# A change to a kernel

A Trainium2 kernel in raw Bass. Each change is traced through the code before it is run; then its result is given, and at the end why.

## The inputs

The reference program's inputs, by name, type and shape:

~~~text
L0_attn_u: float32 [4, 1024, 256]
L0_attn_in_w: float32 [256, 768]
L0_attn_in_b: float32 [768]
L0_attn_short_w: float32 [768, 3]
L0_attn_short_b: float32 [768]
L0_attn_mlp_w1: float32 [3, 64]
L0_attn_mlp_b1: float32 [64]
L0_attn_mlp_w2: float32 [64, 64]
L0_attn_mlp_b2: float32 [64]
L0_attn_mlp_w3: float32 [64, 64]
L0_attn_mlp_b3: float32 [64]
L0_attn_mlp_wo: float32 [64, 256]
L0_attn_freq: float32 [1, 64]
L0_attn_filt_bias: float32 [256]
L0_attn_out_w: float32 [256, 256]
L0_attn_out_b: float32 [256]
L0_ffn_w1: float32 [1024, 256]
L0_ffn_b1: float32 [1024]
L0_ffn_w2: float32 [256, 1024]
L0_ffn_b2: float32 [256]
L0_c: float32 [4, 256]
L0_wmod: float32 [256, 1536]
L1_attn_Wq: float32 [256, 1024]
L1_attn_Wk: float32 [256, 256]
L1_attn_Wv: float32 [256, 256]
L1_attn_Wo: float32 [1024, 256]
L1_ffn_Wr: float32 [256, 8]
L1_ffn_br: float32 [8]
L1_ffn_W1: float32 [8, 256, 256]
L1_ffn_b1: float32 [8, 256]
L1_ffn_W2: float32 [8, 256, 256]
L1_ffn_b2: float32 [8, 256]
L1_c: float32 [4, 256]
L1_wmod: float32 [256, 1536]
~~~

## The kernel

This version passes the check below. Parts that the changes do not touch are left out, as marked.

~~~python
from contextlib import ExitStack
import numpy as np
import concourse.bass as bass
from concourse import mybir
F32 = mybir.dt.float32
F32R = mybir.dt.float32r
U32 = mybir.dt.uint32
ALU = mybir.AluOpType
ACT = mybir.ActivationFunctionType
AX = mybir.AxisListType.X
P = 128
B, L, D = 4, 1024, 256
NT = L // P
ND = D // P
HALF = 512
NHALF = L // HALF
EPS = 1e-5
S = 256
NB = L // S
ST = S // P
FILT = 64
EMB = 3
INNER = 3 * D
# ... lines 24 to 26 left out
HID = 1024
NH1 = HID // P
HEADS, KV, HD = 16, 4, 64
GQ = HEADS // KV
QCOL, KCOL, VCOL = 0, HEADS * HD, (HEADS + KV) * HD
QKV = (HEADS + 2 * KV) * HD
# ... lines 33 to 57 left out
    return [(w, i) for w, i in rows if w < HEADS]
EXPERTS, TOPK = 8, 2
# ... lines 60 to 66 stand in the diff
        "mod_picked": 2, "conv_done": 6, "vx_done": 2, "y_dve": 7, "prod_done": 3, "re_read": 1, "yv_done": 4,
        "var_done": 8, "hrow_done": 32, "h_lo_done": 16, "g_lo_done": 16, "rope_a": 20, "rope_done_dve": 2,
        "rope_lo": 10, "nm_done": 16, "low_dve": 80, "inverse_done": 16, "oT_done": 16, "top_done": 1,
        "w1_split": 2, "x_done": 1, "tap_made": 1, "edge_done": 6, "gates_mixed": 1, "bias_added": 6, "y_pool": 3,
        "rstd_done": 8, "causal_made": 1, "rope_done": 8, "v_done": 4, "low_pool": 112, "x_loaded": 16,
        "gates_loaded": 16, "first_rows0": 64, "first_cols": 64, "first_rows1": 64, "m_loaded0": 128,
        "q_loaded2": 160, "k_loaded1": 96, "m_loaded1": 128, "rope_stored0": 48, "q2_loaded0": 112,
# ... lines 74 to 79 stand in the diff
ROUND = float(1.5 * 2 ** 23)
def shape_constants():
# ... lines 82 to 99 left out
    rope = np.tile(np.stack([cos.T, sin.T], axis=1), (P // (HD // 2), 1, 1))
    c = lambda a: np.ascontiguousarray(a, dtype=np.float32)
    return {"fwd": c(fwd), "inv": c(inv), "zT": c(z.T), "decay": c(decay), "rope": c(rope)}
def adaln_hyena_binffn_gqa_moe(nc, d, out, gate_scratch, kf_scratch, q_scratch, k_scratch, inverse_scratch, scratch):
    es = ExitStack()
    with es:
        def sb(name, shape, dt=F32, stack=es):
            return stack.enter_context(nc.sbuf_tensor(name, shape, dt))
        def sem(name):
            return es.enter_context(nc.semaphore(name))
# ... lines 110 to 112 left out
        wqkv = sb("wqkv", [P, 2, ND, QKV], F32R)
        wo = sb("wo", [P, HEADS * HD // P, D])
        rope = sb("rope", [P, 2, L])
        mrow = sb("mrow", [P, L])
        wr = sb("wr", [P, 2, ND, EXPERTS], F32R)
# ... lines 118 to 125 left out
        alpha1 = sb("alpha1", [P, NH1])
        rows = sb("rows", [P, 2, D])
        alpha2 = sb("alpha2", [P, D])
        modT = sb("modT", [P, 2, 4, ND, B])
# ... lines 130 to 146 left out
        zT = tmp[0:EMB, :, :, :].rearrange("p a b n -> p (a b n)")
        gabs, gsgn = hfull[0:B, 0, :], hfull[0:B, 1, :]
        with ExitStack() as a:
            in_w = sb("in_w", [P, 2, ND, INNER], F32R, a)
            sgn1 = sb("sgn1", [P, ND, HID], F32R, a)
# ... lines 152 to 154 left out
            with ExitStack() as ak:
                inv = sb("inv", [P, 3 * ST, S], F32, ak)
                Kf = sb("Kf", [P, NB, 3, ST * D], F32, ak)
                with ExitStack() as a0:
                    fwd_old = sb("fwd_old", [P, ST, 2 * S], F32, a0)
                    kern = sb("kern", [P, NT, D], F32, a0)
                    decay = sb("decay", [P, NT, D], F32, a0)
                    w2T = sb("w2T", [P, NH1, D], F32, a0)
                    fw1 = sb("fw1", [EMB, FILT], F32, a0)
                    fw23 = sb("fw23", [FILT, 2, FILT], F32, a0)
                    fwo = sb("fwo", [FILT, D], F32, a0)
                    fb = sb("fb", [FILT, 4], F32, a0)
                    ang = sb("ang", [FILT, L], F32, a0)
                    sine = sb("sine", [FILT, L], F32, a0)
                    wr_raw = sb("wr_raw", [P, ND, EXPERTS], F32, a0)
                    cT = sb("cT", [P, 2, ND, B], F32, a0)
                    grow = sb("grow", [B, 2, 2 * D], F32, a0)
                    ones = sb("ones", [P, P], F32, a0)
                with ExitStack() as a1:
# ... lines 174 to 176 left out
                    vrow = sb("vrow", [P, NT, D], F32, a1)
# ... lines 178 to 183 stand in the diff
                    (1, 3): three(spare[:, 3 * ST * D:]), (2, 2): work[:, 0:3, :]}
# ... lines 185 to 237 left out
        def stored_at(k):
            if k in (0, 2):
                return k_scratch[:, :, k // 2 * HALF:(k // 2 + 1) * HALF]
# ... lines 241 to 256 stand in the diff
                 "m_loaded1", "v_copied",
# ... lines 258 to 261 left out
        for n in names:
# ... lines 263 to 274 stand in the diff
            return at(f"q_loaded{u % QRING}", 32 * (u // QRING + (u % QRING > 0)))
# ... lines 276 to 298 left out
        class Banks:
            def __init__(self):
                self.reset()
            def reset(self):
                self.low, self.batch = 0, 0
                self.at, self.uses, self.frees, self.owner, self.chunk = 0, [0] * 8, [0] * 8, [None] * 8, {}
            def take(self, pe, key, n=1, until=None, at=None, counted=True):
                if at is None:
                    while self.at % n:
                        self.at += 1
                    b = self.low + self.at % (8 - self.low)
                    self.at += n
                else:
                    b = at
                for q in range(b, b + n):
                    if self.owner[q] is not None:
                        pe.wait_ge(*self.owner[q])
                self.uses[b] += counted
                if until is None:
                    self.frees[b] += 1
                    until = (freed[b], self.frees[b])
                for q in range(b, b + n):
                    self.owner[q] = until
                self.chunk[self.batch, key] = (b, self.uses[b])
                return b
            def held(self, key):
                return self.chunk[self.batch, key][0]
            def wait(self, eng, key):
# ... lines 327 to 346 stand in the diff
                for n, (a, c, q) in enumerate(pairs):
                    i = mm(o, lhs(a, q), rhs(c, q), start=n == 0, stop=n == len(pairs) - 1)
                return i
            def sign_mm(o, lhs, rhs, pairs):
# ... lines 351 to 398 stand in the diff
                        if m:
                            terms_ += [(fwd, ST * (m - 1) + q, q) for q in range(ST)]
                        for n, (tab, t, q) in enumerate(terms_):
# ... lines 402 to 416 stand in the diff
                            pe.wait_ge(*at("hrow_done", k * NT + t + 1))
                        i = tr(ps[:, b, u * P:(u + 1) * P], hrow[:, t, dt * P:(dt + 1) * P], ident[:, :])
# ... lines 419 to 426 stand in the diff
                for e in range(2):
                    b = bk.take(pe, ("rope", k, e), until=at("rope_a", 2 * k + e + 1))
                    h, c = k % 2 if k >= 4 else k // 2, col + e * P
                    split_mm(ps[:, b, :], lambda a, q: wqkv[:, a, q, c:c + P],
                             lambda a, q: hT[:, a, q, h * HALF:(h + 1) * HALF], ND).then_inc(ready[b], 1)
# ... lines 432 to 477 left out
            def values(u, c, j):
                g, n = u // GQ, NBLK * u + 4 * c + j
                lo, hi = max(c * HALF, j * P), (c + 1) * HALF
                if j == 0:
                    bk.take(pe, ("pv", u, c), until=at("o_done", NHALF * u + c + 1), at=c, counted=False)
                    if u == c == 0:
                        pe.wait_ge(*at("v_done", NT // 2))
                pe.wait_ge(*at("exp_done", n + 1))
                o = ps[0:HD + 1, c, lo - c * HALF:HALF]
                high, low = psplit[:, n % PRING, 0, 0:hi - lo], psplit[:, n % PRING, 1, 0:hi - lo]
                mm(o, vhi[:, g, j, :], high, start=j == 0, stop=False)
                mm(o, vlo[:, g, j, :], high, start=False, stop=False)
                pe.wait_ge(*low_made(n))
                mm(o, vhi[:, g, j, :], low, start=False, stop=j == 4 * c + 3).then_inc(s["pv_done"], 1)
# ... lines 492 to 504 left out
            def spectra(j):
                pe.wait_ge(*at("vrow_done", NHALF * (ND - 1) + j // 2 + 1))
                b = bk.take(pe, ("vf", j), 3, at=VBANK[j],
                            until=spectrum_read(j))
# ... lines 509 to 532 left out
            def long_out(h):
                pe.wait_ge(*at("yv_done", ND * (h + 1)))
                for t in range(4 * h, 4 * h + 4, 2):
# ... lines 536 to 540 left out
                    i.then_inc(ready[b], 1)
            def route():
                h_ready(LN_MOE, 0)
                b = bk.take(pe, ("router",))
                split_mm(ps[0:1, b, 0:EXPERTS], lambda a, q: hT[:, a, q, 0:1], lambda a, q: wr[:, a, q, :], ND)\
# ... lines 546 to 553 stand in the diff
                        gated_rows(0)
# ... lines 555 to 613 left out
                for n in range(NBLK - LAG, NBLK):
                    values(HEADS - 1, *BLOCKS[n])
                def attended(t, u, b, some):
                    for q in some:
# ... lines 618 to 623 stand in the diff
                    for u in range(2):
                        attended(t, u, b, range(HEADS // 2 - 1))
                pe.wait_ge(*at("oT_done", HEADS))
                for t, b in first:
                    attended(t, 0, b, (HEADS // 2 - 1,))
                    attended(t, 1, b, (HEADS // 2 - 1,)).then_inc(ready[b], 1)
# ... lines 630 to 640 left out
                for k in range(TOPK):
                    pe.wait_ge(*at("w1_split", k + 1))
                    for h in range(NHALF):
                        if k == 0 and h:
                            h_ready(LN_MOE, h)
                        for n in range(ND):
                            b = bk.take(pe, ("moe1", k, h, n), until=at("egelu_done", (k * NHALF + h) * ND + n + 1))
                            split_mm(ps[:, b, :], lambda a, q: w1s[:, k, a, q, n * P:(n + 1) * P],
                                     lambda a, q: hT[:, a, q, h * HALF:(h + 1) * HALF], ND).then_inc(ready[b], 1)
# ... lines 650 to 652 left out
                for t in range(0, NT, 2):
                    b = bk.take(pe, ("moe2", t))
                    pe.wait_ge(*at("egelu_done", ND * NHALF + ND * (t // 4 + 1)))
                    for u in range(2):
                        for n in range(TOPK * ND):
                            i = mm(ps[:, b, u * D:(u + 1) * D], geT[:, n, (t + u) * P:(t + u + 1) * P],
                                   w2e[:, n // ND, n % ND, :], start=n == 0, stop=n == TOPK * ND - 1)
# ... lines 660 to 684 stand in the diff
                    b = bk.wait(act, ("ln", k, h, dt))
                    if n >= 2:
                        act.wait_ge(*at("h_lo_done", n - 1))
                    args = {"bias": mod[:, 0, dt:dt + 1], "scale": mod[:, 1, dt:dt + 1]}
# ... lines 689 to 699 stand in the diff
                    act.wait_ge(*at("rest_stored1", 16 * 2))
# ... lines 701 to 706 left out
                A(split_of(k)[:, 0], turned(k)[:, 0:2, :], ACT.Copy).then_inc(s["rope_hi"], 1)
            def turn_maxima(u):
                b = bk.wait(act, ("nm", u))
# ... lines 710 to 757 left out
            for bi in range(B):
                begin(bi)
                act.wait_ge(*at("tap_made", 1))
                for n, e in enumerate(E_ORDER):
# ... lines 762 to 765 left out
                    dst = tapped(e)
# ... lines 767 to 820 left out
                for k in range(TOPK):
                    act.wait_ge(*at(f"expert_loaded{k}", 16 * 3))
                    for h in range(NHALF):
                        for n in range(ND):
                            b = bk.wait(act, ("moe1", k, h, n))
                            A(geT[:, k * ND + n, h * HALF:(h + 1) * HALF], ps[:, b, :], ACT.Gelu,
                              bias=b1e[:, k, n:n + 1]).then_inc(s["egelu_done"], 1)
                if bi + 1 < B:
                    for h in range(NHALF):
# ... lines 830 to 838 stand in the diff
                    .then_inc(freed[b], 1)
# ... lines 840 to 847 stand in the diff
                V.tensor_scalar(gsgn, grow[:, layer, :], 0.0, 2.0, ALU.is_ge, ALU.mult)
                dve.drain()
                V.tensor_scalar(gabs, gabs, 0.25, None, ALU.max)
                V.tensor_scalar(gsgn, gsgn, -1.0, None, ALU.add)
# ... lines 852 to 859 stand in the diff
                    b = bk.wait(dve, ("filter", layer, h))
                    V.tensor_scalar(ang[:, h * HALF:(h + 1) * HALF], ps[0:FILT, b, :], fb[:, layer:layer + 1],
                                    fb[:, 3:4], ALU.add, ALU.mult).then_inc(freed[b], 1)
# ... lines 863 to 867 left out
                V.scalar_tensor_tensor(out=ang[:, :], in0=turn[:, :], scalar=-TWO_PI_HI, in1=ang[:, :],
                                       op0=ALU.mult, op1=ALU.add)
                dve.drain()
                V.scalar_tensor_tensor(out=ang[:, :], in0=turn[:, :], scalar=-TWO_PI_LO, in1=ang[:, :],
                                       op0=ALU.mult, op1=ALU.add)
# ... lines 873 to 895 stand in the diff
            def normed(k, h, src):
# ... lines 897 to 901 left out
                V.tensor_scalar(var[:, four], mv[:, four, 1], EPS, None, ALU.add).then_inc(s["var_done"], 1)
                dve.wait_ge(*at("rstd_done", k * NHALF + h + 1))
                for t in range(4 * h, 4 * h + 4):
                    V.tensor_scalar(hrow[:, t, :], src[:, t, :], mv[:, t, 0:1], rstd[:, t:t + 1],
                                    ALU.subtract, ALU.mult).then_inc(s["hrow_done"], 1)
            def h_low(k, h):
                for dt in range(ND):
                    n = (k * NHALF + h) * ND + dt
                    cols = slice(h * HALF, (h + 1) * HALF)
                    dve.wait_ge(*at("hT_done", n + 1))
                    V.tensor_tensor(hT[:, 1, dt, cols], hfull[:, n % 2, :], hT[:, 0, dt, cols].bitcast(F32),
                                    ALU.subtract).then_inc(s["h_lo_done"], 1)
            def split(dst, src, done=None):
                V.tensor_copy(dst[0], src)
                dve.drain()
                i = V.tensor_tensor(dst[1], src, dst[0].bitcast(F32), ALU.subtract)
                if done is not None:
                    i.then_inc(done, 1)
            def pick_first(bi):
# ... lines 921 to 941 stand in the diff
                for t in tiles or range(4 * h, 4 * h + 4, 2):
                    b = bk.wait(dve, (name, t))
                    r = (t // 2) % 2
                    V.tensor_tensor(tmp[:, r, :, :], ps[:, b, :].rearrange("p (t n) -> p t n", t=2),
                                    gate.unsqueeze(1).broadcast_to([P, 2, D]), ALU.mult).then_inc(freed[b], 1)
# ... lines 947 to 962 left out
                V.tensor_tensor(r[:, 1, :], r[:, 1, :], r[:, 2, :], ALU.add).then_inc(s["rope_done_dve"], 1)
# ... lines 964 to 987 left out
            def scale(u):
# ... lines 989 to 1010 left out
            for bi in range(B):
# ... lines 1012 to 1015 left out
                for n, e in enumerate(E_ORDER):
                    dst = tapped(e)
                    b = bk.wait(dve, ("up", n, 1)) - 1
# ... lines 1019 to 1024 left out
                    V.scalar_tensor_tensor(out=dst[:, 2:L], in0=u[:, 0:L - 2], scalar=short_w[:, e, 0:1],
                                           in1=dst[:, 2:L], op0=ALU.mult, op1=ALU.add).then_inc(s["conv_done"], 1)
                    if n == 3:
                        dve.drain()
                        dve.wait_ge(*at("vx_done", 1))
                        V.tensor_tensor(vx[:, 1, :], vx[:, 1, :], x1[:, :], ALU.mult).then_inc(s["vx_done"], 1)
                for i in range(NB):
                    multiply(0, i, Yf[i]).then_inc(s["y_dve"], 1)
                for i in range(1, NB):
                    multiply(1, i, made[1, i]).then_inc(s["prod_done"], 1)
                dve.wait_ge(*at("y_pool", 1))
# ... lines 1036 to 1040 left out
                V.tensor_tensor(Yf[2], Yf[2], made[2, 2], ALU.add).then_inc(s["y_dve"], 1)
                multiply(3, 3, spectrum(3))
                dve.wait_ge(*at("y_pool", 3))
                V.tensor_tensor(Yf[3], Yf[3], spectrum(2), ALU.add).then_inc(s["y_dve"], 1)
# ... lines 1045 to 1053 left out
                for h in range(NHALF):
                    for n in range(NH1):
# ... lines 1056 to 1063 left out
                        V.tensor_tensor(gT[:, 1, n, cols], gfull[:, m % 4, :], gT[:, 0, n, cols].bitcast(F32),
                                        ALU.subtract).then_inc(s["g_lo_done"], 1)
                add_to_x("ffn2", 0, escale[:, 0, :], bias=2)
                normed(LN_ATT, 0, x)
                add_to_x("ffn2", 1, escale[:, 0, :], bias=2, tiles=(4,))
# ... lines 1069 to 1074 stand in the diff
                turn_and_add(1)
                low(0)
# ... lines 1077 to 1123 left out
                if bi + 1 < B:
                    pick_first(bi + 1)
                    dve.wait_ge(*at("x_next_loaded", 16))
                    dve.wait_ge(*at("hT_done", (LN_MOE + 1) * NHALF * ND))
# ... lines 1128 to 1132 left out
                for h in range(NHALF):
                    add_to_x("moe2", h, escale[:, 1, :], bias=3, norm_follows=False)
# ... lines 1135 to 1141 stand in the diff
            G.memset(mrow[:, :], 0.0)
            G.memset(neghalf[:, :], -0.5)
# ... lines 1144 to 1148 left out
            pool.drain().then_inc(s["const_made"], 1)
            def normed(k, h):
                four = slice(4 * h, 4 * h + 4)
                pool.wait_ge(*at("var_done", k * NHALF + h + 1))
                G.tensor_tensor(rstd[:, four], var[:, four], neghalf[:, four], ALU.pow).then_inc(s["rstd_done"], 1)
# ... lines 1154 to 1161 left out
            G.tensor_tensor(tap_b[:, :], tap_b[:, :], edge[:, :, 0], ALU.add)
            pool.drain()
            G.tensor_scalar(edge[:, :, :], edge[:, :, :], -1.0, 0.0, ALU.mult, ALU.add)
# ... lines 1165 to 1171 stand in the diff
                                        terms[:, n, :].unsqueeze(1).broadcast_to([P, 2, D]), ALU.add)
                q.then_inc(s["bias_added"], 1)
            def normed_then_bias(k, h, n):
                normed(k, h)
                pool.wait_ge(*at("hrow_done", k * NT + 4 * h + 4))
# ... lines 1177 to 1188 left out
                G.tensor_tensor(r[:, 1, :], r[:, 1, :], r[:, 2, :], ALU.add).then_inc(s["rope_done"], 1)
# ... lines 1190 to 1196 left out
            for bi in range(B):
# ... lines 1198 to 1254 left out
                pool.wait_ge(*at("hrow_done", LN_MOE * NT + NT))
                for h in range(NHALF):
# ... lines 1257 to 1316 stand in the diff
                    sp.wait_ge(*at("rope_lo", k + 1))
                    dma(stored_at(k), flat_split(k)).then_inc(rope_stored(k)[0], 16)
                def load_key(g, cols, done):
                    one = k_scratch[g * 32:(g + 1) * 32, :, cols]
                    dma(khl[0:HD, g % 2, cols].bitcast(F32), one[:, 0:2]).then_inc(done, 16)
                    dma(khl[HD:P, g % 2, cols].bitcast(F32), one[:, 2:4]).then_inc(done, 16)
                    dma(k2[0:HD, g % 2, cols].bitcast(F32), one[:, 0:2]).then_inc(done, 16)
# ... lines 1324 to 1387 left out
                sp.wait_ge(*at("top_done", 1))
                chosen = [bass.ds(nc.sync.value_load(topi[0:1, k:k + 1], min_val=0, max_val=EXPERTS - 1), 1)
                          for k in range(TOPK)]
                for k, one in enumerate(chosen):
                    dma(w1e[:, k, :, :], d["W1"][one].rearrange("e p q n -> p (e q) n")).then_inc(s[f"w1_loaded{k}"], 16)
                for k, one in enumerate(chosen):
                    for dst, src in ((w2e[:, k, :, :], d["W2"][one].rearrange("e p q n -> p (e q) n")),
                                     (b1e[:, k, :], d["b1"][one].rearrange("e p q -> p (e q)")),
                                     (b2e[:, k, :], d["b2"][one, :].broadcast_to([P, D]))):
                        dma(dst, src, allow_slow_non_contiguous=True).then_inc(s[f"expert_loaded{k}"], 16)
# ... lines 1398 to 1404 stand in the diff
                                     + [(Kf[:, :, :, :].rearrange("p m k n -> p (m k n)"), kf_scratch),
                                        (out_w[:, :, :], d["out_w"]), (fwd[:, :, :], d["fwd"][:, 0]),
                                        (inv[:, :, :], d["inv"])]):
                        dma(dst, src).then_inc(s["l0_loaded"], 16)
                    sp.wait_ge(*at("l0_loaded", 16 * 7))
                sp.wait_ge(*at("x_done", 1))
                dma(out[bi:bi + 1, :, :].rearrange("a (t p) n -> p (a t) n", p=P), x[:, :, :])\
                    .then_inc(stored, 16)
            sp.wait_ge(stored, 16 * B)
# ... lines 1414 to 1423 left out
    o["L0_ffn_w1"] = tiles(g["L0_ffn_w1"], NH1)
    o["w1T"] = tiles(np.ascontiguousarray(g["L0_ffn_w1"].T), ND)
    o["w2T"] = tiles(np.ascontiguousarray(g["L0_ffn_w2"].T), NH1)
    o["in_w"] = tiles(g["L0_attn_in_w"], ND)
    o["out_w"] = tiles(g["L0_attn_out_w"], ND)
    o["wo"] = tiles(g["L1_attn_Wo"], HEADS * HD // P)
    o["wr"] = tiles(g["L1_ffn_Wr"], ND)
# ... lines 1431 to 1441 left out
    o["wqkv"] = tiles(np.concatenate([q, k, g["L1_attn_Wv"]], axis=1), ND)
# ... lines 1443 to 1447 left out
    o["wmod0"] = tiles(g["L0_wmod"], ND)
    o["wmod1"] = tiles(g["L1_wmod"], ND)
    return o
def kernel(**inputs):
# ... lines 1452 to 1459 left out
    gate_scratch = nc.dram_tensor("gate_scratch", (B, 4 * D), F32, kind="Internal").ap()
# ... lines 1461 to 1469 left out
~~~

## The check

Each version is built for the chip and then run in the instruction-level simulator with its race detector on. The run must end, and the outputs must be finite and agree with the reference within bounds. A version can fail by a data race, a semaphore race, a deadlock, NaN or inf, wrong values, a read of memory that it has not written, or a refusal by the build. The simulator fills memory that was never written with NaN and refuses most reads of bytes that still belong to an earlier tile. The race detector takes semaphore waits and drains, with what follows from them, as order. Queue order serves between TensorE's matmuls and transposes, except in the row-tile case below; on another engine it does not order a compute instruction's write after an earlier compute instruction's read, whatever the distance. It also counts as data races, when nothing orders them, two engines on one PSUM bank and 32-partition quadrant, reads included; two matmuls from different row tiles of one tiling mode into one bank and quadrant; and two Pool instructions in which different Q7 cores both read or both write the same 16 partitions, the cores being counted from each operand's start partition. A wait on an engine's compute instruction covers its earlier compute instructions. Most reads of SBUF or PSUM bytes last written under another tensor's name are refused, padding included.

## Change 1, to the kernel above

~~~diff
--- before.py
+++ after.py
@@ -60,7 +60,7 @@
 E_ORDER = (4, 2, 5, 3, 0, 1)
 VBANK = (0, 3, 0, 3)
 LN_FFN, LN_ATT, LN_MOE, LN_NEXT = range(4)
-NLOADED = 16
+NLOADED = 11
 EACH = {"re_done": 4, "pv_done": 192, "tap_done": 12, "vrow_done": 4, "re_copied": 4, "hT_done": 16,
         "gelu_done": 16, "rope_hi": 10, "v_copied": 4, "rest_stored0": 32, "next_loaded": 48, "rest_stored1": 32,
         "q_loaded1": 160, "q2_loaded1": 128, "nmr_done": 16, "exp_done": 192, "o_done": 32, "egelu_done": 8,
@@ -74,6 +74,8 @@
         "q_loaded0": 160, "sum_loaded": 256, "inverse_stored": 256, "inverse_loaded": 256, "rope_stored1": 48,
         "k_loaded0": 48, "w1_loaded0": 16, "w1_loaded1": 16, "expert_loaded0": 48, "expert_loaded1": 48,
         "x_next_loaded": 16, "l0_loaded": 112}
+SETUP = -1
+MADE = {"mod_picked": 1, "var_done": 2, "rstd_done": 2, "hrow_done": 8, "hT_done": 4, "h_lo_done": 4}
 PI_DOWN = 3.1415925
 TWO_PI_HI = 6.28125
 TWO_PI_LO = float(2 * np.pi - 6.28125)
@@ -178,6 +180,10 @@
                     Ya = sb("Ya", [P, NB - 1, 3, ST * D], F32, a1)
             turn, w1rows = sine, hrow
             wraw = spare[:, 0:ND * 6 * D].rearrange("p (q n) -> p q n", q=ND)
+            wmod = [wraw, Kf[:, 0:2, :, :].rearrange("p m k n -> p m (k n)")]
+            in_raw = Kf[:, 3, :, :].rearrange("p k n -> p (k n)").rearrange("p (q n) -> p q n", q=ND)
+            qkv_raw = [wo[:, :, :].rearrange("p q n -> p (q n)")[:, 0:QKV],
+                       rope[:, :, :].rearrange("p c n -> p (c n)")[:, 0:QKV]]
             three = lambda flat: flat[:, 0:3 * ST * D].rearrange("p (k n) -> p k n", k=3)
             Yf = [Ya[:, i, :, :] for i in range(NB - 1)] + [three(spare[:, :])]
             made = {(1, 1): work[:, 0:3, :], (1, 2): three(hrow[:, :, :].rearrange("p t n -> p (t n)")),
@@ -241,16 +247,14 @@
             h, g = (k // 2, 0) if k < 4 else (k % 2, k // 2 - 1)
             return q_scratch[g % 2, :, :, h * HALF:(h + 1) * HALF]
         ps = es.enter_context(nc.psum_tensor("ps", [P, 8, HALF], F32))
-        bar = sem("bar")
-        go = {e: sem("go_" + e) for e in ("tensor", "vector", "scalar", "gpsimd")}
         weights_stored = sem("weights_stored")
         stored = sem("stored")
-        names = ["loaded", "loaded_filter", "loaded_c", "loaded_windows", "const_made", "filter_angle",
+        names = ["loaded", "loaded_filter", "loaded_c", "loaded_windows", "loaded_mod0", "loaded_mod1", "loaded_in", "loaded_qkv", "loaded_w1", "loaded_w2", "loaded_rows", "const_made", "filter_angle",
                  "filter_sine", "kern_done", "kf_copied", "kf_mixed", "re_done", "re_copied", "re_read", "abs_done", "silu_done", "gate_rows", "gate_stored",
                  "mod_picked", "x_loaded", "x_next_loaded", "gates_loaded", "gates_mixed", "var_done",
                  "rstd_done", "hrow_done", "hT_done", "bias_added", "tap_made", "tap_done", "edge_done", "conv_done", "vx_done",
                  "vrow_done", "prod_done", "y_dve", "y_pool", "yv_done", "gelu_done", "g_lo_done", "h_lo_done",
-                 "w1_split", "sgn_done", "raw_used", "loaded_raw", "l0_loaded", "rope_a", "rope_done", "rope_done_dve", "rope_hi",
+                 "w1_split", "sgn_done", "raw_used", "qkv_split", "loaded_late", "l0_loaded", "rope_a", "rope_done", "rope_done_dve", "rope_hi",
                  "rope_lo", "rest_stored0", "rest_stored1", "rope_stored0", "rope_stored1", "first_rows0", "first_rows1", "first_cols", "next_loaded",
                  "q_loaded0",
                  "q_loaded1", "q_loaded2", "q2_loaded0", "q2_loaded1", "k_loaded0", "k_loaded1", "v_done", "nm_done", "nmr_done", "m_loaded0",
@@ -263,12 +267,11 @@
             s[n] = sem(n)
         ready = [sem(f"ready{i}") for i in range(8)]
         freed = [sem(f"freed{i}") for i in range(8)]
-        cleared = list(s.values()) + ready + freed
-        nums = [q.num for q in cleared]
-        assert nums == list(range(nums[0], nums[0] + len(nums)))
-        now = {"batch": 0}
+        now = {"batch": SETUP}
         def at(name, n):
-            return s[name], n + now["batch"] * EACH.get(name, 0)
+            if now["batch"] == SETUP:
+                return s[name], n
+            return s[name], n + MADE.get(name, 0) + now["batch"] * EACH.get(name, 0)
         def m_loaded(u):
             return at(f"m_loaded{u % 2}", 16 * (u // 2 + 1))
         def q_loaded(u):
@@ -327,20 +330,16 @@
                 b, use = self.chunk[self.batch, key]
                 eng.wait_ge(ready[b], use)
                 return b
-        banks = {"setup": Banks(), "batch": Banks()}
+        bk = Banks()
         def begin(bi):
-            now["batch"] = banks["batch"].batch = bi
-            banks["batch"].at = 0
-        def part_ends(eng, name):
-            eng.drain().then_inc(bar, 1)
-            eng.wait_ge(go[name], 1)
-            eng.sem_clear(go[name])
+            now["batch"] = bk.batch = bi
+            bk.at = 0
         def tapped(e):
             return {0: x0[:, e % ND, :], 1: x1[:, :], 2: vx[:, e % ND, :]}[e // ND]
         block = es.enter_context(nc.Block())
         @block.tensor
         def _(pe):
-            begin(0)
+            begin(SETUP)
             mm, tr = nc.tensor.matmul, nc.tensor.transpose
             def split_mm(o, lhs, rhs, tiles):
                 pairs = [(a, c, q) for q in range(tiles) for a, c in ((0, 0), (0, 1), (1, 0))]
@@ -351,48 +350,43 @@
                 for n, (a, q) in enumerate(pairs):
                     i = mm(o, lhs(a, q), rhs(a, q), start=n == 0, stop=n == len(pairs) - 1)
                 return i
-            def modulation(layer):
-                pe.wait_ge(*at("silu_done", 1))
-                pe.wait_ge(*at("loaded_raw", 16 * (layer + 1)))
-                b = bk.take(pe, ("modT", layer))
-                for n, kind in enumerate((0, 1, 3, 4)):
+            MOD_BANK, GATE_BANK = (2, 5), (3, 4)
+            KINDS = (0, 1, 3, 4)
+            def modulation(layer, some):
+                if some[0] == 0:
+                    pe.wait_ge(*at("silu_done", 1))
+                    pe.wait_ge(*at(f"loaded_mod{layer}", 16))
+                    bk.take(pe, ("modT", layer), at=MOD_BANK[layer])
+                b = bk.held(("modT", layer))
+                for n in some:
                     for dt in range(ND):
                         o = (n * ND + dt) * B
                         for q in range(ND):
-                            i = mm(ps[:, b, o:o + B], wraw[:, q, kind * D + dt * P:kind * D + (dt + 1) * P],
+                            i = mm(ps[:, b, o:o + B], wmod[layer][:, q, KINDS[n] * D + dt * P:KINDS[n] * D + (dt + 1) * P],
                                    cT[:, layer, q, :], start=q == 0, stop=q == ND - 1)
-                i.then_inc(ready[b], 1)
-                b = bk.take(pe, ("gate", layer))
+                if some[-1] == 3:
+                    i.then_inc(ready[b], 1)
+            def gate(layer):
+                b = bk.take(pe, ("gate", layer), at=GATE_BANK[layer])
                 for n, kind in enumerate((2, 5)):
                     for q in range(ND):
                         i = mm(ps[0:B, b, n * D:(n + 1) * D], cT[:, layer, q, :],
-                               wraw[:, q, kind * D:(kind + 1) * D], start=q == 0, stop=q == ND - 1)
+                               wmod[layer][:, q, kind * D:(kind + 1) * D], start=q == 0, stop=q == ND - 1)
                 i.then_inc(ready[b], 1)
-            bk = banks["setup"]
-            pe.wait_ge(*at("loaded_filter", 16 * 9))
-            for layer in range(3):
+            def filtered(layer):
+                pe.wait_ge(*at("loaded_filter", 16 * (9 if layer else 4)))
                 if layer:
                     pe.wait_ge(*at("filter_sine", layer))
                 for h in range(NHALF):
-                    b = bk.take(pe, ("filter", layer, h))
+                    b = bk.take(pe, ("filter", layer, h), at=h)
                     w = fw1[:, :] if layer == 0 else fw23[:, layer - 1, :]
                     src = zT if layer == 0 else sine
                     mm(ps[0:FILT, b, :], w, src[:, h * HALF:(h + 1) * HALF], start=True, stop=True)\
                         .then_inc(ready[b], 1)
-                if layer != 1:
-                    modulation(layer // 2)
-            pe.wait_ge(*at("filter_sine", 3))
-            for t in range(0, NT, 2):
-                b = bk.take(pe, ("kern", t), until=at("kern_done", t // 2 + 1))
-                for u in range(2):
-                    i = mm(ps[:, b, u * D:(u + 1) * D], sine[:, (t + u) * P:(t + u + 1) * P], fwo[:, :],
-                           start=True, stop=True)
-                i.then_inc(ready[b], 1)
-            pe.wait_ge(*at("loaded_windows", 16 * 3))
-            pe.wait_ge(*at("kern_done", NT // 2))
-            for m in range(NB):
+            def kernel_spectrum(m):
                 for c in range(2):
-                    b = bk.take(pe, ("kf", m, c), until=(s[("kf_copied", "kf_mixed")[c]], m + 1))
+                    b = bk.take(pe, ("kf", m, c), until=at(("kf_copied", "kf_mixed")[c], m + 1),
+                                at=(6 + 2 * m + c) % 8)
                     for ft in range(ST):
                         col = (c * ST + ft) * P
                         terms_ = [(fwd_old, ST * m + q, q) for q in range(ST)]
@@ -402,15 +396,34 @@
                             i = mm(ps[:, b, ft * D:(ft + 1) * D], tab[:, q, col:col + P], kern[:, t, :],
                                    start=n == 0, stop=n == len(terms_) - 1)
                     i.then_inc(ready[b], 1)
+            filtered(0)
+            modulation(0, (0, 1, 2))
+            filtered(1)
+            modulation(0, (3,))
+            gate(0)
             pe.wait_ge(*at("const_made", 1))
             pe.wait_ge(*at("abs_done", 1))
-            b = bk.take(pe, ("alpha2",))
+            b = bk.take(pe, ("alpha2",), at=GATE_BANK[1])
             for q in range(NH1):
                 i = mm(ps[:, b, 0:D], ones[:, :], w2T[:, q, :], start=q == 0, stop=q == NH1 - 1)
             i.then_inc(ready[b], 1)
+            filtered(2)
+            modulation(1, (0, 1, 2, 3))
+            pe.wait_ge(*at("filter_sine", 3))
+            for t in range(0, NT, 2):
+                b = bk.take(pe, ("kern", t), until=at("kern_done", t // 2 + 1), at=(6, 7, 0, 1)[t // 2])
+                for u in range(2):
+                    i = mm(ps[:, b, u * D:(u + 1) * D], sine[:, (t + u) * P:(t + u + 1) * P], fwo[:, :],
+                           start=True, stop=True)
+                i.then_inc(ready[b], 1)
+            gate(1)
+            pe.wait_ge(*at("loaded_windows", 16 * 3))
+            pe.wait_ge(*at("kern_done", NT // 2))
+            kernel_spectrum(0)
             def normed(k, h):
                 for dt in range(ND):
-                    b = bk.take(pe, ("ln", k, h, dt), until=at("hT_done", (k * NHALF + h) * ND + dt + 1))
+                    b = bk.take(pe, ("ln", k, h, dt), until=at("hT_done", (k * NHALF + h) * ND + dt + 1),
+                                at=(2, 3, 5, 4)[2 * h + dt] if now["batch"] == SETUP else None)
                     for u in range(4):
                         t = 4 * h + u
                         if dt == 0:
@@ -419,8 +432,8 @@
                     i.then_inc(ready[b], 1)
             for h in range(NHALF):
                 normed(0, h)
-            part_ends(pe, "tensor")
-            bk = banks["batch"]
+            for m in range(1, NB):
+                kernel_spectrum(m)
             def h_ready(k, h):
                 pe.wait_ge(*at("h_lo_done", (k * NHALF + h + 1) * ND))
             def project(k, col):
@@ -546,8 +559,8 @@
                     .then_inc(ready[b], 1)
             for bi in range(B):
                 begin(bi)
+                pe.wait_ge(*at("h_lo_done", 0))
                 if bi:
-                    pe.wait_ge(*at("h_lo_done", 0))
                     pe.wait_ge(*at("l0_loaded", 0))
                 for n, e in enumerate(E_ORDER):
                     if n == 4:
@@ -618,6 +631,7 @@
                         i = mm(ps[:, b, u * D:(u + 1) * D], oT[:, q, (t + u) * P:(t + u + 1) * P], wo[:, q, :],
                                start=q == 0 and (u == 0 or t >= 4), stop=q == HEADS // 2 - 1 and (u == 1 or t >= 4))
                     return i
+                pe.wait_ge(*at("loaded_late", 16 * 2))
                 pe.wait_ge(*at("oT_done", HEADS - 2))
                 first = [(t, bk.take(pe, ("out1", t))) for t in (0, 2)]
                 for t, b in first:
@@ -660,25 +674,34 @@
                     i.then_inc(ready[b], 1)
         @block.scalar
         def _(act):
-            begin(0)
+            begin(SETUP)
             A = nc.scalar.activation
-            bk = banks["setup"]
+            load = nc.scalar.dma_start
+            load(cT[:, :, :, :], d["cT"], allow_slow_non_contiguous=True).then_inc(s["loaded_c"], 16)
+            load(wmod[0], d["wmod0"]).then_inc(s["loaded_mod0"], 16)
+            load(w2T[:, :, :], d["w2T"]).then_inc(s["loaded_w2"], 16)
+            load(wmod[1], d["wmod1"]).then_inc(s["loaded_mod1"], 16)
+            load(in_raw, d["in_w"]).then_inc(s["loaded_in"], 16)
             act.wait_ge(*at("loaded_c", 16))
             A(cT[:, :, :, :], cT[:, :, :, :], ACT.Silu).then_inc(s["silu_done"], 1)
-            for layer in range(3):
+            def sines(layer):
                 act.wait_ge(*at("filter_angle", layer + 1))
                 A(sine[:, :], ang[:, :], ACT.Sin).then_inc(s["filter_sine"], 1)
-            act.wait_ge(*at("loaded", 16 * NLOADED))
-            A(sgn1[:, :, :], x[:, :, :].rearrange("p t n -> p (t n)").rearrange("p (q n) -> p q n", q=ND), ACT.Sign)\
-                .then_inc(s["sgn_done"], 1)
+            sines(0)
+            act.wait_ge(*at("loaded_w2", 16))
             A(sgn2[:, :, :], w2T[:, :, :], ACT.Sign).then_inc(s["sgn_done"], 1)
             act.drain()
             A(w2T[:, :, :], w2T[:, :, :], ACT.Abs).then_inc(s["abs_done"], 1)
-            for m in range(NB):
+            sines(1)
+            act.wait_ge(*at("loaded_w1", 16))
+            A(sgn1[:, :, :], x[:, :, :].rearrange("p t n -> p (t n)").rearrange("p (q n) -> p q n", q=ND), ACT.Sign)\
+                .then_inc(s["sgn_done"], 1)
+            sines(2)
+            b = bk.wait(act, ("alpha2",))
+            A(alpha2[:, :], ps[:, b, 0:D], ACT.Copy, scale=1.0 / HID).then_inc(freed[b], 1)
+            def copy_spectrum(m):
                 b = bk.wait(act, ("kf", m, 0))
                 A(Kf[:, m, 2, :], ps[:, b, :], ACT.Copy).then_inc(s["kf_copied"], 1)
-            b = bk.wait(act, ("alpha2",))
-            A(alpha2[:, :], ps[:, b, 0:D], ACT.Copy, scale=1.0 / HID).then_inc(freed[b], 1)
             def normed(k, h, mod):
                 for dt in range(ND):
                     n = (k * NHALF + h) * ND + dt
@@ -689,11 +712,12 @@
                     A(hfull[:, n % 2, :], ps[:, b, :], ACT.Identity, **args)
                     A(hT[:, 0, dt, h * HALF:(h + 1) * HALF], ps[:, b, :], ACT.Identity, **args)\
                         .then_inc(s["hT_done"], 1)
+            copy_spectrum(0)
             act.wait_ge(*at("mod_picked", 1))
             for h in range(NHALF):
                 normed(0, h, modn)
-            part_ends(act, "scalar")
-            bk = banks["batch"]
+            for m in range(1, NB):
+                copy_spectrum(m)
             def high(k):
                 act.wait_ge(*rope_sum(k))
                 if k == 4:
@@ -830,9 +854,8 @@
                         normed(LN_NEXT, h, modn)
         @block.vector
         def _(dve):
-            begin(0)
+            begin(SETUP)
             V = nc.vector
-            bk = banks["setup"]
             def modulation(layer):
                 b = bk.wait(dve, ("modT", layer))
                 V.tensor_copy(modT[:, layer, :, :, :].rearrange("p k t b -> p (k t b)"), ps[:, b, 0:4 * ND * B])\
@@ -840,8 +863,10 @@
                 dve.drain()
                 for k in (1, 3):
                     V.tensor_scalar(modT[:, layer, k, :, :], modT[:, layer, k, :, :], 1.0, None, ALU.add)
+            def copy_gate(layer):
                 b = bk.wait(dve, ("gate", layer))
                 V.tensor_copy(grow[:, layer, :], ps[0:B, b, :]).then_inc(freed[b], 1)
+            def bound_gate(layer):
                 dve.drain()
                 V.scalar_tensor_tensor(out=gabs, in0=grow[:, layer, :], scalar=-1.0, in1=grow[:, layer, :],
                                        op0=ALU.mult, op1=ALU.max)
@@ -852,8 +877,8 @@
                 dve.drain()
                 V.tensor_tensor(grow[:, layer, :], gabs, gsgn, ALU.mult).then_inc(s["gate_rows"], 1)
                 dve.drain()
-            dve.wait_ge(*at("loaded_filter", 16 * 9))
-            for layer in range(3):
+            def angles(layer):
+                dve.wait_ge(*at("loaded_filter", 16 * (9 if layer else 4)))
                 if layer:
                     dve.wait_ge(*at("filter_sine", layer))
                 for h in range(NHALF):
@@ -873,23 +898,26 @@
                 dve.drain()
                 V.tensor_scalar(ang[:, :], ang[:, :], PI_DOWN, -PI_DOWN, ALU.min, ALU.max)\
                     .then_inc(s["filter_angle"], 1)
-                if layer == 0:
-                    modulation(0)
+            def mix_spectrum(m):
+                b = bk.wait(dve, ("kf", m, 1))
+                dve.wait_ge(*at("kf_copied", m + 1))
+                V.tensor_tensor(Kf[:, m, 0, :], ps[:, b, :], Kf[:, m, 2, :], ALU.subtract)
+                V.tensor_tensor(Kf[:, m, 1, :], ps[:, b, :], Kf[:, m, 2, :], ALU.add).then_inc(s["kf_mixed"], 1)
+            angles(0)
+            angles(1)
+            modulation(0)
+            angles(2)
+            copy_gate(0)
+            dve.wait_ge(*at("loaded_rows", 16))
+            V.reduce_sum(alpha1[:, :], w1rows[:, :, :], AX, apply_absolute_value=True)
+            modulation(1)
+            V.tensor_scalar(alpha1[:, :], alpha1[:, :], 1.0 / D, None, ALU.mult)
             dve.wait_ge(*at("loaded_windows", 16 * 3))
             for t in range(0, NT, 2):
                 b = bk.wait(dve, ("kern", t))
                 V.tensor_tensor(kern[:, t:t + 2, :], ps[:, b, :].rearrange("p (t n) -> p t n", t=2),
                                 decay[:, t:t + 2, :], ALU.mult).then_inc(s["kern_done"], 1)
-            modulation(1)
-            dve.wait_ge(*at("loaded", 16 * NLOADED))
-            V.reduce_sum(alpha1[:, :], w1rows[:, :, :], AX, apply_absolute_value=True)
-            dve.drain()
-            V.tensor_scalar(alpha1[:, :], alpha1[:, :], 1.0 / D, None, ALU.mult)
-            for m in range(NB):
-                b = bk.wait(dve, ("kf", m, 1))
-                dve.wait_ge(*at("kf_copied", m + 1))
-                V.tensor_tensor(Kf[:, m, 0, :], ps[:, b, :], Kf[:, m, 2, :], ALU.subtract)
-                V.tensor_tensor(Kf[:, m, 1, :], ps[:, b, :], Kf[:, m, 2, :], ALU.add).then_inc(s["kf_mixed"], 1)
+            copy_gate(1)
             def stats(src, tiles):
                 for t in tiles:
                     V.bn_stats(stat[:, t, :], src[:, t, :])
@@ -921,21 +949,26 @@
                 V.tensor_copy(modn[:, :, :].rearrange("p k t -> p (k t)"),
                               modT[:, 0, 0:2, :, :].rearrange("p k t b -> p (k t) b")[:, :, bi:bi + 1]
                               .rearrange("p n b -> p (n b)")).then_inc(s["mod_picked"], 1)
-            dve.wait_ge(*at("loaded_raw", 16 * 3))
-            split([in_w[:, a, :, :] for a in range(2)], wraw[:, :, 0:INNER], s["raw_used"])
-            split([wr[:, a, :, :] for a in range(2)], wr_raw[:, :, :])
-            dve.wait_ge(*at("loaded_raw", 16 * 4))
-            split([wqkv[:, a, :, :] for a in range(2)], wraw[:, :, :])
-            dve.drain()
             pick_first(0)
             dve.wait_ge(*at("x_loaded", 16))
             for h in range(NHALF):
                 stats(x, range(4 * h, 4 * h + 4))
                 normed(0, h, x)
+            dve.wait_ge(*at("loaded_in", 16))
+            split([in_w[:, a, :, :] for a in range(2)], in_raw, s["raw_used"])
             for h in range(NHALF):
                 h_low(0, h)
-            part_ends(dve, "vector")
-            bk = banks["batch"]
+            mix_spectrum(0)
+            for layer in range(2):
+                bound_gate(layer)
+            mix_spectrum(1)
+            dve.wait_ge(*at("loaded_qkv", 16 * 2))
+            for q in range(ND):
+                split([wqkv[:, a, q, :] for a in range(2)], qkv_raw[q], s["qkv_split"])
+            mix_spectrum(2)
+            dve.wait_ge(*at("loaded", 16 * NLOADED))
+            split([wr[:, a, :, :] for a in range(2)], wr_raw[:, :, :])
+            mix_spectrum(3)
             def add_to_x(name, h, gate, bias=0, norm_follows=True, tiles=None):
                 if bias:
                     dve.wait_ge(*at("bias_added", NHALF * (bias - 1) + h + 1))
@@ -1069,6 +1102,7 @@
                 h_low(LN_ATT, 0)
                 add_to_x("ffn2", 1, escale[:, 0, :], bias=2, tiles=(6,))
                 normed(LN_ATT, 1, x)
+                dve.wait_ge(*at("loaded_late", 16 * 2))
                 rotate(0)
                 h_low(LN_ATT, 1)
                 rotate(1)
@@ -1135,7 +1169,7 @@
                 dve.drain().then_inc(s["x_done"], 1)
         @block.gpsimd
         def _(pool):
-            begin(0)
+            begin(SETUP)
             G = nc.gpsimd
             G.memset(ones[:, :], 1.0)
             G.memset(ident[:, :], 0.0)
@@ -1165,7 +1199,6 @@
             pool.drain()
             for h in range(NHALF):
                 normed(0, h)
-            part_ends(pool, "gpsimd")
             def add_bias(h, n):
                 for t in range(4 * h, 4 * h + 4, 2):
                     q = G.tensor_tensor(x[:, t:t + 2, :], x[:, t:t + 2, :],
@@ -1257,60 +1290,53 @@
                     add_bias(h, 2)
         @block.sync
         def _(sp):
-            begin(0)
+            begin(SETUP)
             dma = nc.sync.dma_start
-            for dst, src in ((zT, d["zT"]), (fw1[:, :], d["L0_attn_mlp_w1"]), (fw23[:, 0, :], d["L0_attn_mlp_w2"]),
-                             (fw23[:, 1, :], d["L0_attn_mlp_w3"]), (fwo[:, :], d["L0_attn_mlp_wo"]),
-                             (fb[:, 0:1], d["L0_attn_mlp_b1"]), (fb[:, 1:2], d["L0_attn_mlp_b2"]),
-                             (fb[:, 2:3], d["L0_attn_mlp_b3"]), (fb[:, 3:4], d["L0_attn_freq"])):
+            for dst, src in ((zT, d["zT"]), (fw1[:, :], d["L0_attn_mlp_w1"]),
+                             (fb[:, 0:1], d["L0_attn_mlp_b1"]), (fb[:, 3:4], d["L0_attn_freq"]),
+                             (fw23[:, 0, :], d["L0_attn_mlp_w2"]), (fb[:, 1:2], d["L0_attn_mlp_b2"]),
+                             (fw23[:, 1, :], d["L0_attn_mlp_w3"]), (fb[:, 2:3], d["L0_attn_mlp_b3"]),
+                             (fwo[:, :], d["L0_attn_mlp_wo"])):
                 dma(dst, src, allow_slow_non_contiguous=True).then_inc(s["loaded_filter"], 16)
-            dma(cT[:, :, :, :], d["cT"], allow_slow_non_contiguous=True).then_inc(s["loaded_c"], 16)
-            dma(wraw[:, :, :], d["wmod0"]).then_inc(s["loaded_raw"], 16)
+            w1T = x[:, :, :].rearrange("p t n -> p (t n)")
+            dma(w1T, d["w1T"].rearrange("p q n -> p (q n)")).then_inc(s["loaded_w1"], 16)
             for dst, src in ((decay[:, :, :], d["decay"]), (fwd[:, :, :], d["fwd"][:, 0]),
                              (fwd_old[:, :, :], d["fwd"][:, 1])):
                 dma(dst, src).then_inc(s["loaded_windows"], 16)
-            banks["setup"].wait(sp, ("gate", 0))
-            dma(wraw[:, :, :], d["wmod1"]).then_inc(s["loaded_raw"], 16)
-            w1T = x[:, :, :].rearrange("p t n -> p (t n)")
-            loads = [(w1T, d["w1T"].rearrange("p q n -> p (q n)")), (w2T[:, :, :], d["w2T"]),
-                     (w1rows[:, :, :], d["L0_ffn_w1"]), (wr_raw[:, :, :], d["wr"]),
+            dma(w1rows[:, :, :], d["L0_ffn_w1"]).then_inc(s["loaded_rows"], 16)
+            loads = [(wr_raw[:, :, :], d["wr"]),
                      (inv[:, :, :], d["inv"]), (out_w[:, :, :], d["out_w"]),
-                     (wo[:, :, :], d["wo"]), (rope[:, :, :], d["rope"]),
                      (br[:, :], d["L1_ffn_br"]), (in_b[:, :], d["in_b"]),
                      (short_w[:, :, :], d["short_w"]), (short_b[:, :], d["short_b"]), (filt_b[:, :], d["filt_b"]),
                      (ffn_b1[:, :], d["ffn_b1"]), (rows[:, 0, :], d["L0_attn_out_b"].partition_broadcast(P)),
                      (rows[:, 1, :], d["L0_ffn_b2"].partition_broadcast(P))]
             assert len(loads) == NLOADED
+            for q in range(ND):
+                dma(qkv_raw[q], d["wqkv"][:, q, :]).then_inc(s["loaded_qkv"], 16)
+            sp.wait_ge(*at("sgn_done", 2))
+            dma(x[:, :, :], d["x"][0].rearrange("(t p) n -> p t n", p=P)).then_inc(s["x_loaded"], 16)
             for dst, src in loads:
                 dma(dst, src, allow_slow_non_contiguous=True).then_inc(s["loaded"], 16)
-            banks["setup"].wait(sp, ("gate", 1))
-            dma(wraw[:, :, 0:INNER], d["in_w"]).then_inc(s["loaded_raw"], 16)
-            sp.wait_ge(*at("gate_rows", 2))
-            dma(gate_scratch, grow[:, :, :].rearrange("b l n -> b (l n)")).then_inc(s["gate_stored"], 16)
-            sp.wait_ge(*at("sgn_done", 1))
-            dma(x[:, :, :], d["x"][0].rearrange("(t p) n -> p t n", p=P)).then_inc(s["x_loaded"], 16)
-            sp.wait_ge(*at("raw_used", 1))
-            dma(wraw[:, :, :], d["wqkv"]).then_inc(s["loaded_raw"], 16)
             flat = {n: t for n, t in (("in_w", in_w[:, :, :, :].rearrange("p a q n -> p (a q n)")),
                                       ("sgn1", sgn1[:, :, :].rearrange("p q n -> p (q n)")),
                                       ("sgn2", sgn2[:, :, :].rearrange("p q n -> p (q n)")))}
-            sp.wait_ge(*at("sgn_done", 2))
+            sp.wait_ge(*at("qkv_split", 2))
+            for dst, src in ((wo[:, :, :], d["wo"]), (rope[:, :, :], d["rope"])):
+                dma(dst, src).then_inc(s["loaded_late"], 16)
+            sp.wait_ge(*at("raw_used", 1))
             for n in flat:
                 dma(scratch[n], flat[n].bitcast(F32)).then_inc(weights_stored, 16)
+            sp.wait_ge(*at("gate_rows", 2))
+            dma(gate_scratch, grow[:, :, :].rearrange("b l n -> b (l n)")).then_inc(s["gate_stored"], 16)
             sp.wait_ge(*at("kf_mixed", NB))
             dma(kf_scratch, Kf[:, :, :, :].rearrange("p m k n -> p (m k n)")).then_inc(weights_stored, 16)
             sp.wait_ge(*at("gate_stored", 16))
-            sp.wait_ge(bar, 4)
-            sp.sem_clear(range(nums[0], nums[-1] + 1))
-            sp.sem_clear(bar)
-            for e in go:
-                sp.sem_inc(go[e], 1)
             for bi in range(B):
                 begin(bi)
                 if bi:
                     sp.wait_ge(stored, 16 * bi)
-                dma(x[:, :, :], d["x"][bi:bi + 1, :, :].rearrange("a (t p) n -> p (a t) n", p=P))\
-                    .then_inc(s["x_loaded"], 16)
+                    dma(x[:, :, :], d["x"][bi:bi + 1, :, :].rearrange("a (t p) n -> p (a t) n", p=P))\
+                        .then_inc(s["x_loaded"], 16)
                 dma(gates[:, :, :].rearrange("p k n -> p (k n)"),
                     gate_scratch[bi:bi + 1, :].broadcast_to([P, 4 * D])).then_inc(s["gates_loaded"], 16)
                 def store(k):
@@ -1398,7 +1424,7 @@
                 if bi + 1 < B:
                     dma(xn[:, :, :], d["x"][bi + 1:bi + 2, :, :].rearrange("a (t p) n -> p (a t) n", p=P))\
                         .then_inc(s["x_next_loaded"], 16)
-                banks["batch"].wait(sp, ("out1", NT - 2))
+                bk.wait(sp, ("out1", NT - 2))
                 sp.wait_ge(weights_stored, 16 * 4)
                 if bi + 1 < B:
                     for dst, src in ([(flat[n].bitcast(F32), scratch[n]) for n in flat]
~~~

### Trace

1. The diff, hunk by hunk.
 - Constants: NLOADED goes from 16 to 11; SETUP and MADE are new.
 - New views: wmod[1] and in_raw lie in Kf, qkv_raw in wo and rope.
 - bar, the go semaphores and the clear of the semaphores in `cleared` go; at() adds MADE instead; new loaded_* semaphores and qkv_split appear.
 - One Banks object replaces two.
 - PE: setup is reordered with explicit banks 0 to 7; the first loaded_filter wait becomes partial.
 - Batch PE: h_lo_done is awaited in every batch, loaded_late before out1.
 - ACT: five DMAs on its queue, work reordered.
 - DVE: angles, modulation, gates, splits and spectrum mixing are interleaved.
 - Pool: part_ends goes.
 - SP: loads are reordered, x is loaded once for batch 0, wo and rope come late.

2. Semaphore offsets. Do the old counts survive without the clear? MADE has mod_picked 1, var_done 2, rstd_done 2, hrow_done 8, hT_done 4, h_lo_done 4. Setup does one pick_first, two normed halves, eight hrow tiles, and four (h, dt) pairs for hT and h_low. In batch 0, `at("h_lo_done", 0)` is 4; in batch 1 it is 4+16, which includes batch 0's LN_NEXT. x_loaded has no MADE entry, but its setup load takes the place of batch 0's load: 16 serves batch 0 and 32 batch 1. These agree.

3. Banks. Filter uses 0 and 1; modT 2 and 5; gate 3 and 4; alpha2 4; kern 6, 7, 0, 1; kf m=0 uses 6, 7, m=1 uses 0, 1, m=2 uses 2, 3, m=3 uses 4, 5; ln uses 2, 3, 5, 4. Bank 4 runs alpha2 (freed by ACT, count 1), gate 1 (freed by DVE, count 2), ln (hT_done 4), then kf(3,0). Each take waits on the owner before it. modT 0 stays open on bank 2 across filtered(1), which uses 0 and 1; each of its groups finishes its q loop before the next starts. The first batch inherits the owners through the same object. This closes for the filter, modT, gate, alpha2, kern, ln and kf takes.

4. Could setup deadlock? SP waits sgn_done 2 before x and `loaded`. ACT raises the second after sines(1) and loaded_w1, neither of which needs x. SP's next wait is qkv_split 2. DVE reaches that split after mix_spectrum(1), which needs kf(1), hence PE's ln transposes, x, and the Pool's rstd. x and `loaded` are both issued before the qkv_split wait. ACT's normed n=2 needs h_lo_done 1; DVE gives that after in_raw's split, whose load ACT issued at its start. No cycle is seen.

5. Views of Kf. wmod[1] holds 2·3·512 = 3072 floats, and ND·6·D is 3072. in_raw holds 1536 = 2·768. Can ACT or DVE overwrite wmod[1] too early? PE reads it in modulation(1) and gate(1), both before kernel_spectrum(0); the writers wait on that spectrum's ready, which covers the earlier matmuls. Can copy_spectrum(3) overwrite in_raw during DVE's split? ACT at n=3 waits `at("h_lo_done", n - 1)`, value 2, and h_low follows the split on DVE. Closed.

6. qkv_raw. 1536 columns fit in the 2048 of each host. SP overwrites wo and rope only after `sp.wait_ge(*at("qkv_split", 2))`; each increment sits on the second reader of its source. PE and DVE wait loaded_late 32, the full count of two DMAs, before out1 and rotate. Closed for the printed readers.

7. hfull as gabs and gsgn. bound_gate now runs after both h_low halves on DVE. Its first statement is dve.drain(), which separates the earlier hfull reads from the new write; ACT's setup writes were awaited through hT_done. hrow as w1rows: modulation(1) drains between reduce_sum and both the alpha1 scaling and the later hrow writes. Both hold.

8. The filter loads. SP now issues nine DMAs in the order zT, fw1, b1, freq, w2, b2, w3, b3, wo, all with `.then_inc(s["loaded_filter"], 16)` and no wait between them; the total is 144. PE and DVE each wait `at("loaded_filter", 16 * (9 if layer else 4))`, which for layer 0 is 64. Does 64 mean that zT, fw1, b1 and freq have landed? The old wait was 144, which only all nine DMAs can produce. 64 out of 144 in flight can be made of any increments, for example zT 16, b1 16, freq 16, b2 16 with fw1 outstanding.

9. Is there an order that saves it? All nine go through SP's queue, but the Trainium skill's DMA page says completion is not FIFO per issuing engine. On HWDGE a DMA on k < 16 engines posts 16−k at once, so a later small one can fill the count for an earlier one. The same page warns that with several DMAs in flight on one semaphore a partial count does not tell which bytes have landed, and advises a semaphore per slot. fw1 has 3 partitions and fb columns 64, so k differs between these transfers. Nothing between SP's fourth and fifth issue holds back the later increments. The suspicion stands: a wait for 64 that different increments can meet. It also leaves `mm(ps[0:FILT, b, :], w, ...)` and the DVE read of fb unordered with the loads of zT, fw1 and fb.

10. The other new waits, for contrast. loaded_mod0, mod1, in, w1, w2 and rows carry one DMA each and are awaited at 16. loaded_windows is awaited at 48 of 48, loaded_qkv and loaded_late at 32 of 32, and the eleven entries of `loads` match NLOADED. Only loaded_filter is awaited below what is in flight.

11. The lost barrier, for tensors of a0 and a1 on shared bytes. PE's readers are covered by its own later ready increments. The grow DMA is awaited only by SP, through gate_stored; whether writes to an a1 tensor over it are ordered after that depends on left-out batch lines (gates_loaded, tap_made). It stays undecided and comes later than step 8.

12. Ranking. The partial loaded_filter wait is met first, at the first matmul and the first DVE angle, and the code permits it on every run. Its nature is a semaphore threshold that several DMAs' increments can satisfy, so a semaphore race is expected ahead of a data race on fw1 or fb. Banks, offsets and views otherwise hold. The forecast is failure as a semaphore race.

Verdict before the run: it fails with a semaphore race (chance of passing: 13 in 100).

### Result

The version failed with a semaphore race.

~~~text
SemaphoreRace: DVE (I-17959) waits for semaphore $103 loaded_filter >= 64, which can be met by SP (I-23551) (incremented it to 16), SP (I-23552) (incremented it to 32), SP (I-23553) (incremented it to 48), SP (I-23554) (incremented it to 64) and also by SP (I-23556) (incremented it to 96), SP (I-23557) (incremented it to 112), SP (I-23558) (incremented it to 128), SP (I-23559) (incremented it to 144): on hardware the wait may pass after either.
~~~

## Trying a fix

Step 8 found this: DVE's `loaded_filter` wait for 64 is layer 0's; later loads, raising it to 96 through 144, can also meet it. PE's identical wait shares the fault. The first four loads need their own semaphore, leaving five to fill `loaded_filter` to 80.

~~~diff
--- before.py
+++ after.py
@@ -259,5 +259,5 @@
                  "q_loaded0",
                  "q_loaded1", "q_loaded2", "q2_loaded0", "q2_loaded1", "k_loaded0", "k_loaded1", "v_done", "nm_done", "nmr_done", "m_loaded0",
-                 "m_loaded1", "v_copied",
+                 "m_loaded1", "v_copied", "loaded_first",
                  "exp_done", "causal_made", "low_pool", "low_dve", "pv_done", "o_done", "sum_loaded", "inverse_done",
                  "inverse_stored", "inverse_loaded", "oT_done", "top_done", "w1_loaded0", "w1_loaded1",
@@ -375,5 +375,5 @@
                 i.then_inc(ready[b], 1)
             def filtered(layer):
-                pe.wait_ge(*at("loaded_filter", 16 * (9 if layer else 4)))
+                pe.wait_ge(*(at("loaded_filter", 16 * 5) if layer else at("loaded_first", 16 * 4)))
                 if layer:
                     pe.wait_ge(*at("filter_sine", layer))
@@ -879,5 +879,5 @@
                 dve.drain()
             def angles(layer):
-                dve.wait_ge(*at("loaded_filter", 16 * (9 if layer else 4)))
+                dve.wait_ge(*(at("loaded_filter", 16 * 5) if layer else at("loaded_first", 16 * 4)))
                 if layer:
                     dve.wait_ge(*at("filter_sine", layer))
@@ -1294,6 +1294,7 @@
             dma = nc.sync.dma_start
             for dst, src in ((zT, d["zT"]), (fw1[:, :], d["L0_attn_mlp_w1"]),
-                             (fb[:, 0:1], d["L0_attn_mlp_b1"]), (fb[:, 3:4], d["L0_attn_freq"]),
-                             (fw23[:, 0, :], d["L0_attn_mlp_w2"]), (fb[:, 1:2], d["L0_attn_mlp_b2"]),
+                             (fb[:, 0:1], d["L0_attn_mlp_b1"]), (fb[:, 3:4], d["L0_attn_freq"])):
+                dma(dst, src, allow_slow_non_contiguous=True).then_inc(s["loaded_first"], 16)
+            for dst, src in ((fw23[:, 0, :], d["L0_attn_mlp_w2"]), (fb[:, 1:2], d["L0_attn_mlp_b2"]),
                              (fw23[:, 1, :], d["L0_attn_mlp_w3"]), (fb[:, 2:3], d["L0_attn_mlp_b3"]),
                              (fwo[:, :], d["L0_attn_mlp_wo"])):
~~~

Both waits now ask for the full count of their semaphore: 64 from four loads, 80 from five. Layers 1 and 2 follow layer 0 on each engine, so they have both sets. The patch spends one more semaphore, which should fit. The larger risk is a race that the first fault hid where the setup barrier was removed, in left-out batch lines that reuse setup bytes. A pass is more likely than not. Chance of passing: 70 in 100.

The patched version failed with a data race.

~~~text
RaceCondition: Single-core race (core 0)
WRITE(Ya) without proper synchronization with prior op READ(grow) that updates gate_stored to 16, but this WRITE only waited on gate_stored >= 0. The prior op is SDMA packets on HWDGE queue of SP (qSPDynamicHW) engines 0,1,2,3 (#33 on engine 0).
Prior Instruction I-23588 :  SP DMACopy wait:S[gate_rows]>=2 out=[dt.float32@gate_scratch_set:[[1024, 4], [1, 1024]]] in=[dt.float32@grow_set:[[1024, 4], [1, 1024]]] queue=qSPDynamicHW mode=Copy oob_is_err=True cce_op=AluOpType.bypass single_packet=False ant_dge_precooked=True  update:S[gate_stored]+=16
Current Instruction I-18167 : DVE TensorTensor out=[dt.float32@Ya_set+1536:[[4608, 128], [1, 1536]]] in=[dt.float32@ps_set:[[4096, 128], [1, 1536]], dt.float32@Kf_set+1536:[[6144, 128], [1, 1536]]] op=AluOpType.mult  update:S[y_dve]++1
~~~

### A second try, on top of the first

The first fault is gone: no semaphore race on `loaded_filter` is reported, and the simulator now reaches a data race that it hid, the one step 11 left undecided. SP's I-23588 reads `grow` into `gate_scratch` and raises `gate_stored` to 16. DVE's I-18167 writes `Ya` from element 1536, the second slot, which is `multiply(0, 1, Yf[1])`. Its `y_dve` update agrees. `grow` lies in `a0` and `Ya` in `a1`, on shared bytes. SP's wait for `gate_stored` used to precede the `go` increments that freed DVE. The change removed those, so DVE's raise of `gate_rows` orders the DMA after DVE, but nothing orders `Ya` after the DMA's read. DVE has to wait for 16 itself; the end of its setup precedes all its batch writes.

~~~diff
--- before.py
+++ after.py
@@ -970,4 +970,5 @@
             split([wr[:, a, :, :] for a in range(2)], wr_raw[:, :, :])
             mix_spectrum(3)
+            dve.wait_ge(*at("gate_stored", 16))
             def add_to_x(name, h, gate, bias=0, norm_follows=True, tiles=None):
                 if bias:
~~~

The count of 16 comes from one DMA, so no other increment can meet the wait. SP issues that DMA after `qkv_split`, `raw_used` and `gate_rows`, all raised earlier on DVE, so no cycle forms. Engines that later wait on DVE's batch work inherit the order. What remains is another reuse of setup bytes in left-out batch lines, such as a writer over `Kf` or the stored weights; those stores were unawaited at the old barrier too, which lowers that risk. Chance of passing: 73 in 100.

The patched version passed the check.

The run confirms that the two patches together pass the check; the patched version was not run on a chip. They cure both faults. The DVE wait at the end of setup orders more than `grow` needs: DVE's first batch work, before `multiply(0, i, Yf[i])`, can no longer overlap the `gate_scratch` store. A wait just before that loop would keep the overlap, but whether it would be enough rests on left-out lines, such as the other a1 tensors in lines 174 to 176. The change otherwise stands.

## Why change 1 failed

The first rule is from the Trainium skill's DMA page: completion is not FIFO per issuing engine, and a partial count of DMAs sharing a semaphore does not tell which bytes have landed. The passing kernel awaited the total of all nine loads; change 1 awaits 64 of that 144 for layer 0, with the later loads issued behind no wait. A chip could therefore start layer 0 before zT, fw1 or fb has landed (not run).

The second rule is that a DMA's read of SBUF has to be complete before another engine writes those bytes, even under another tensor's name. A wait on the DMA's issuer or on its inputs does not give that; its completion count does, awaited on the writing engine or passed on to it. Before the change, SP awaited the store's completion and only then released the engines through `go`, so every batch write came after it.

The trace in hindsight. Steps 8 and 9 decided the first failure, and step 12 ranked it rightly: a semaphore race was forecast, and one was reported. Step 10's claim that only loaded_filter is awaited below its total holds for the waits it lists. Step 11 asked the right second question, about writes to an a1 tensor over `grow`, but left it undecided. The run of the first try settled it as a data race, and the patched version needed a wait there too. Step 12 passes over that question when it sums up what else holds.

To carry over. When a change lowers a wait on a semaphore that several unordered DMAs in flight increment, check that the awaited count is the total of all of them; otherwise split the semaphore by the group awaited, or order the remaining increments after the wait or after the increments that it counts. When a change removes a barrier, list the DMAs whose completion it passed on, and give each engine that reuses their bytes that order again where no other wait gives it.
